# A change to a kernel

A Trainium2 kernel in Tile for eight cores. Each change is traced through the code before it is run; then its result is given, and at the end why.

## The inputs

From the reference program:

~~~python
kernel_name = 'mk_decoder_postln_d1_seqx_r8_77d78c'
~~~

The reference program's inputs, by name, type and shape, before any split over the cores:

~~~text
x: bfloat16 [64, 128, 128]
ctx_1024: bfloat16 [64, 77, 128]
L0_attn_W_in: bfloat16 [128, 512]
L0_attn_conv_w: bfloat16 [256, 4]
L0_attn_conv_b: bfloat16 [256]
L0_attn_W_x: bfloat16 [256, 96]
L0_attn_W_dt: bfloat16 [64, 256]
L0_attn_b_dt: bfloat16 [256]
L0_attn_A_log: bfloat16 [256, 16]
L0_attn_D: bfloat16 [256]
L0_attn_W_out: bfloat16 [256, 128]
L0_xattn_Wq: bfloat16 [128, 128]
L0_xattn_Wk: bfloat16 [128, 128]
L0_xattn_Wv: bfloat16 [128, 128]
L0_xattn_gru_wih: bfloat16 [384, 128]
L0_xattn_gru_whh: bfloat16 [384, 128]
L0_xattn_gru_bih: bfloat16 [384]
L0_xattn_gru_bhh: bfloat16 [384]
L0_xattn_slot_norm_w: bfloat16 [128]
L0_xattn_input_norm_w: bfloat16 [128]
L0_ffn_Wr: bfloat16 [128, 8]
L0_ffn_br: bfloat16 [8]
L0_ffn_W1: bfloat16 [8, 128, 512]
L0_ffn_W2: bfloat16 [8, 512, 128]
~~~

## The kernel

This version passes the check below.

~~~python
import concourse.bass as bass
import concourse.tile as tile
from concourse import mybir
DT = mybir.dt
F32 = DT.float32
BF = DT.bfloat16
I32 = DT.int32
OP = mybir.AluOpType
AF = mybir.ActivationFunctionType
AX = mybir.AxisListType
PSUM = bass.MemoryType.PSUM
_N_CORES = 8
NB = 8
T = 128
M = 77
GB = 2
NG = NB // GB
GT = GB * T
NS = 16
BIG = 1.0e6
MAGIC = 1597463007.0
def input_shard_spec():
    ax = ("core_a", "core_b", "hbm")
    return {"x": (ax, None, None), "ctx_1024": (ax, None, None)}
def kernel(tc, ins, outs):
    nc = tc.nc
    out = outs[0]
    V, S, P, PE = nc.vector, nc.scalar, nc.gpsimd, nc.tensor
    from contextlib import ExitStack
    with ExitStack() as es:
        es.enter_context(nc.allow_low_precision(reason="bf16 data"))
        cp = es.enter_context(tc.tile_pool(name="const", bufs=1))
        wp = es.enter_context(tc.tile_pool(name="work", bufs=2))
        hp = es.enter_context(tc.tile_pool(name="hstate", bufs=3))
        pg = es.enter_context(tc.tile_pool(name="pgen", bufs=2, space=PSUM))
        pb_ = es.enter_context(tc.tile_pool(name="pscan", bufs=2, space=PSUM))
        py = es.enter_context(tc.tile_pool(name="py", bufs=1, space=PSUM))
        pgate = es.enter_context(tc.tile_pool(name="pgate", bufs=1, space=PSUM))
        pmoe = es.enter_context(tc.tile_pool(name="pmoe", bufs=1, space=PSUM))
        dr = es.enter_context(tc.tile_pool(name="dram", bufs=1, space=bass.MemoryType.DRAM))
        def gen(shape, dtype=F32, name="g"):
            return pg.tile(shape, dtype, name=name, tag="g")
        x_raw = cp.tile([128, NB, 128], BF, name="x_raw")
        nc.sync.dma_start(out=x_raw[:], in_=ins["x"].rearrange("b t c -> t b c"))
        win = cp.tile([128, 512], BF, name="win")
        nc.scalar.dma_start(out=win[:], in_=ins["L0_attn_W_in"][:, :])
        cwb = hp.tile([128, 256, 4], BF, name="cwb", tag="cb")
        nc.gpsimd.dma_start(
            out=cwb[:],
            in_=ins["L0_attn_conv_w"].rearrange("d k -> (d k)").unsqueeze(0).to_broadcast([128, 1024]).rearrange("p (d k) -> p d k", k=4),
        )
        def colload(name, n, eng):
            t = cp.tile([128, n], BF, name="c_" + name)
            eng.dma_start(out=t[:], in_=ins[name].rearrange("(n p) -> p n", p=128))
            t32 = cp.tile([128, n], F32, name="f_" + name)
            V.tensor_copy(t32[:], t[:])
            return t32
        conv_b = colload("L0_attn_conv_b", 2, nc.sync)
        wx = cp.tile([128, 2, 96], BF, name="wx")
        nc.scalar.dma_start(out=wx[:], in_=ins["L0_attn_W_x"].rearrange("(h p) n -> p h n", p=128))
        wdt = cp.tile([64, 256], BF, name="wdt")
        nc.sync.dma_start(out=wdt[:], in_=ins["L0_attn_W_dt"][:, :])
        b_dt = colload("L0_attn_b_dt", 2, nc.scalar)
        alog = cp.tile([128, 2, NS], BF, name="alog")
        nc.sync.dma_start(out=alog[:], in_=ins["L0_attn_A_log"].rearrange("(h p) n -> p h n", p=128))
        Dv = colload("L0_attn_D", 2, nc.scalar)
        wout = cp.tile([128, 2, 128], BF, name="wout")
        nc.sync.dma_start(out=wout[:], in_=ins["L0_attn_W_out"].rearrange("(h p) n -> p h n", p=128))
        ctx = cp.tile([M, NB, 128], BF, name="ctx")
        nc.scalar.dma_start(out=ctx[:], in_=ins["ctx_1024"].rearrange("b m d -> m b d"))
        wsl = colload("L0_xattn_slot_norm_w", 1, nc.sync)
        win_n = colload("L0_xattn_input_norm_w", 1, nc.scalar)
        wq = cp.tile([128, 128], BF, name="wq")
        nc.sync.dma_start(out=wq[:], in_=ins["L0_xattn_Wq"][:, :])
        wk = cp.tile([128, 128], BF, name="wk")
        nc.scalar.dma_start(out=wk[:], in_=ins["L0_xattn_Wk"][:, :])
        wv = cp.tile([128, 128], BF, name="wv")
        nc.sync.dma_start(out=wv[:], in_=ins["L0_xattn_Wv"][:, :])
        wih = cp.tile([128, 3, 128], BF, name="wih")
        nc.scalar.dma_start(out=wih[:], in_=ins["L0_xattn_gru_wih"].rearrange("(g p) d -> p g d", p=128))
        whh = cp.tile([128, 3, 128], BF, name="whh")
        nc.sync.dma_start(out=whh[:], in_=ins["L0_xattn_gru_whh"].rearrange("(g p) d -> p g d", p=128))
        bgr = cp.tile([2, 384], BF, name="bgr")
        nc.scalar.dma_start(out=bgr[0:1, :], in_=ins["L0_xattn_gru_bih"][:].unsqueeze(0))
        nc.scalar.dma_start(out=bgr[1:2, :], in_=ins["L0_xattn_gru_bhh"][:].unsqueeze(0))
        wr = cp.tile([128, 8], BF, name="wr")
        nc.sync.dma_start(out=wr[:], in_=ins["L0_ffn_Wr"][:, :])
        brt = cp.tile([1, 8], BF, name="brt")
        nc.sync.dma_start(out=brt[:], in_=ins["L0_ffn_br"][:].unsqueeze(0))
        w1 = cp.tile([128, 8, 512], BF, name="w1")
        nc.gpsimd.dma_start(out=w1[:], in_=ins["L0_ffn_W1"].rearrange("e h f -> h e f"))
        w2 = cp.tile([128, 8, 4, 128], BF, name="w2")
        nc.gpsimd.dma_start(out=w2[:], in_=ins["L0_ffn_W2"].rearrange("e (c p) d -> p e c d", p=128))
        ones = cp.tile([128, 128], BF, name="ones")
        V.memset(ones[:], 1.0)
        ident = cp.tile([128, 128], BF, name="ident")
        P.affine_select(ident[:], ones[:], pattern=[[-1, 128]], compare_op=OP.is_equal, fill=0.0, base=0, channel_multiplier=1)
        cen = cp.tile([128, 128], BF, name="cen")
        V.tensor_scalar(cen[:], ident[:], 1.0, -1.0 / 128, op0=OP.mult, op1=OP.add)
        ocol = cp.tile([128, 1], BF, name="ocol")
        V.memset(ocol[:], 1.0 / 128)
        onesrow = cp.tile([2, GT], BF, name="onesrow")
        V.memset(onesrow[:], 1.0)
        sel0 = cp.tile([2, GT], BF, name="sel0")
        P.affine_select(sel0[:], onesrow[:], pattern=[[0, GT]], compare_op=OP.is_equal, fill=0.0, base=0, channel_multiplier=1)
        sel1 = cp.tile([2, GT], BF, name="sel1")
        P.affine_select(sel1[:], onesrow[:], pattern=[[0, GT]], compare_op=OP.is_equal, fill=0.0, base=-1, channel_multiplier=1)
        nbig = cp.tile([8, 8, 128], BF, name="nbig")
        V.memset(nbig[:], -BIG)
        nb2 = cp.tile([8, 8, 128], BF, name="nb2")
        P.affine_select(nb2[:], nbig[:], pattern=[[-1, 8], [0, 128]], compare_op=OP.not_equal, fill=0.0, base=0, channel_multiplier=1)
        revi = cp.tile([128, 8], I32, name="revi")
        P.iota(revi[:], pattern=[[-1, 8]], base=8, channel_multiplier=0)
        rev = cp.tile([128, 8], F32, name="rev")
        V.tensor_copy(rev[:], revi[:])
        def newton(out_ap, v, shape, nm):
            yi = wp.tile(shape, I32, name="nwi" + nm)
            V.tensor_scalar(yi[:], v[:].bitcast(I32), -0.5, MAGIC, op0=OP.mult, op1=OP.add)
            y = yi[:].bitcast(F32)
            for it in range(2):
                p = wp.tile(shape, F32, name="nwp%d" % it + nm)
                V.tensor_tensor(p[:], y, y, op=OP.mult)
                q = wp.tile(shape, F32, name="nwq%d" % it + nm)
                V.scalar_tensor_tensor(q[:], p[:], -0.5, v[:], op0=OP.mult, op1=OP.mult)
                if it == 0:
                    y2 = wp.tile(shape, F32, name="nwy" + nm)
                    V.scalar_tensor_tensor(y2[:], q[:], 1.5, y, op0=OP.add, op1=OP.mult)
                    y = y2[:]
                else:
                    V.scalar_tensor_tensor(out_ap, q[:], 1.5, y, op0=OP.add, op1=OP.mult)
        xT = cp.tile([128, NB, 3 + T], BF, name="xT")
        V.memset(xT[:, :, 0:3], 0.0)
        w4 = cp.tile([128, 4, 256], BF, name="w4")
        for k in range(4):
            V.tensor_tensor(w4[:, k, :], win[:, 0:256], cwb[:, :, k], op=OP.mult)
        for c in range(2):
            pt = gen([128, 4, 128], BF)
            for b in range(4):
                PE.transpose(pt[:, b, :], x_raw[:, c * 4 + b, :], ident[:])
            S.copy(xT[:, c * 4:c * 4 + 4, 3:], pt[:])
        negA = cp.tile([128, 2, NS], F32, name="negA")
        S.activation(negA[:], alog[:], AF.Exp)
        V.tensor_scalar(negA[:], negA[:], -1.0, None, op0=OP.mult)
        woc = cp.tile([128, 2, 128], BF, name="woc")
        wsum = cp.tile([128, 2], F32, name="wsum")
        V.tensor_reduce(wsum[:], wout[:], axis=AX.X, op=OP.add)
        V.tensor_scalar(wsum[:], wsum[:], 1.0 / 128, None, op0=OP.mult)
        dg = cp.tile([128, 2, 128], BF, name="dg")
        for h in range(2):
            V.tensor_scalar(woc[:, h, :], wout[:, h, :], wsum[:, h:h + 1], None, op0=OP.subtract)
            V.tensor_scalar(dg[:, h, :], ident[:], Dv[:, h:h + 1], None, op0=OP.mult)
        xb = cp.tile([128, 2, NB, T], BF, name="xb")
        sz = cp.tile([128, 2, NB, T], BF, name="sz")
        for c in range(2):
            bs = slice(c * 4, c * 4 + 4)
            for h in range(2):
                pc = gen([128, 4, T])
                for k in range(4):
                    PE.matmul(pc[:], w4[:, k, h * 128:(h + 1) * 128], xT[:, bs, k:k + T], start=(k == 0), stop=(k == 3))
                S.activation(xb[:, h, bs, :], pc[:], AF.Silu, bias=conv_b[:, h:h + 1])
        for c in range(2):
            bs = slice(c * 4, c * 4 + 4)
            for h in range(2):
                pc = gen([128, 4, T])
                PE.matmul(pc[:], win[:, 256 + h * 128:256 + (h + 1) * 128], xT[:, bs, 3:], start=True, stop=True)
                S.activation(sz[:, h, bs, :], pc[:], AF.Silu)
        wxa = cp.tile([128, 2, 80], BF, name="wxa")
        V.tensor_copy(wxa[:, :, 0:64], wx[:, :, 0:64])
        V.tensor_copy(wxa[:, :, 64:80], wx[:, :, 80:96])
        xd = cp.tile([80, NB, T], BF, name="xd")
        dt = cp.tile([128, 2, NB, T], F32, name="dt")
        dtx = cp.tile([128, 2, NB, T], BF, name="dtx")
        cdram = dr.tile([NB, NS, T], BF, name="cdram")
        Btok = cp.tile([128, NB, NS], BF, name="Btok")
        for c in range(2):
            bs = slice(c * 4, c * 4 + 4)
            px = gen([80, 4, T])
            for h in range(2):
                PE.matmul(px[:], wxa[:, h, :], xb[:, h, bs, :], start=(h == 0), stop=(h == 1))
            V.tensor_copy(xd[:, bs, :], px[:])
            nc.sync.dma_start(out=cdram[bs, :, :].rearrange("b n t -> n b t"), in_=xd[64:80, bs, :])
            for h in range(2):
                pd = gen([128, 4, T])
                PE.matmul(pd[:], wdt[:, h * 128:(h + 1) * 128], xd[0:64, bs, :], start=True, stop=True)
                S.activation(dt[:, h, bs, :], pd[:], AF.Softplus, bias=b_dt[:, h:h + 1])
                V.tensor_tensor(dtx[:, h, bs, :], dt[:, h, bs, :], xb[:, h, bs, :], op=OP.mult)
        pbt = gen([128, NB, NS])
        for b in range(NB):
            for h in range(2):
                PE.matmul(pbt[:, b, :], xb[:, h, b, :], wx[:, h, 64:80], start=(h == 0), stop=(h == 1))
        V.tensor_copy(Btok[:], pbt[:])
        dtxT = cp.tile([128, NB, 2, 128], BF, name="dtxT")
        for b in range(0, NB, 2):
            pt = gen([128, 2, 2, 128], BF)
            for bb in range(2):
                for h in range(2):
                    PE.transpose(pt[:, bb, h, :], dtx[:, h, b + bb, :], ident[:])
            V.tensor_copy(dtxT[:, b:b + 2, :, :], pt[:])
        csq = hp.tile([M, NB, 128], F32, name="csq", tag="bd")
        V.tensor_tensor(csq[:], ctx[:], ctx[:], op=OP.mult)
        cms = cp.tile([M, NB], F32, name="cms")
        V.tensor_reduce(cms[:], csq[:], axis=AX.X, op=OP.add)
        V.tensor_scalar(cms[:], cms[:], 1.0 / 128, 1e-6, op0=OP.mult, op1=OP.add)
        crs = cp.tile([M, NB], F32, name="crs")
        newton(crs[:], cms, [M, NB], "c")
        ctxn = hp.tile([M, NB, 128], BF, name="ctxn", tag="hc")
        V.tensor_tensor(ctxn[:], ctx[:], crs[:].unsqueeze(2).to_broadcast([M, NB, 128]), op=OP.mult)
        cT = cp.tile([128, NB, M + 1], BF, name="cT")
        for c in range(2):
            pt = gen([128, 4, M + 1], BF)
            for b in range(4):
                PE.transpose(pt[:, b, 0:M], ctxn[:, c * 4 + b, :], ident[0:M, 0:M])
            V.tensor_copy(cT[:, c * 4:c * 4 + 4, 0:M], pt[:, :, 0:M])
        pgm = gen([128, 128])
        PE.matmul(pgm[:], wk[:], wq[:], start=True, stop=True)
        gmT = cp.tile([128, 128], BF, name="gmT")
        V.tensor_scalar(gmT[:], pgm[:], win_n[:, 0:1], None, op0=OP.mult)
        wihT = cp.tile([128, 384], BF, name="wihT")
        whhT = cp.tile([128, 384], BF, name="whhT")
        for (w, o) in ((wih, wihT), (whh, whhT)):
            pt = gen([128, 3, 128], BF)
            for g in range(3):
                PE.transpose(pt[:, g, :], w[:, g, :], ident[:])
            V.tensor_copy(o[:].rearrange("p (g d) -> p g d", g=3), pt[:])
        pw = gen([128, 384])
        PE.matmul(pw[:], wv[:], wihT[:], start=True, stop=True)
        wv3 = cp.tile([128, 384], BF, name="wv3")
        V.tensor_scalar(wv3[:], pw[:], win_n[:, 0:1], None, op0=OP.mult)
        wsc = cp.tile([128, 1], F32, name="wsc")
        V.tensor_scalar(wsc[:], wsl[:], float(128 ** -0.5), None, op0=OP.mult)
        KK = cp.tile([128, NB, M + 1], BF, name="KK")
        for c in range(2):
            pk = gen([128, 4, M + 1])
            PE.matmul(pk[:, :, 0:M], gmT[:], cT[:, c * 4:c * 4 + 4, 0:M], start=True, stop=True)
            V.tensor_scalar(KK[:, c * 4:c * 4 + 4, 0:M], pk[:, :, 0:M], wsc[:, 0:1], None, op0=OP.mult)
        V3 = cp.tile([M, NB, 384], BF, name="V3")
        for b in range(NB):
            pv = gen([M, 384])
            PE.matmul(pv[:], cT[:, b, 0:M], wv3[:], start=True, stop=True)
            V.tensor_copy(V3[:, b, :], pv[:])
        dA = []
        for c in range(2):
            dac = cp.tile([128, 2, 4, NS, T], BF, name="dA%d" % c)
            for h in range(2):
                P.memset(dac[:, h, :, :, 0:1], 0.0)
            dA.append(dac)
        def exps(c):
            for h in range(2):
                for n in range(NS):
                    S.activation(dA[c][:, h, :, n, 1:], dt[:, h, c * 4:c * 4 + 4, 1:], AF.Exp, scale=negA[:, h, n:n + 1])
        def layernorm_fm(pc, name, eps):
            c_sb = wp.tile([128, GT], BF, name="lnc")
            S.copy(c_sb[:], pc[:])
            rbc = rms_bc(c_sb, eps)
            o = wp.tile([128, GT], BF, name=name)
            V.tensor_tensor(o[:], c_sb[:], rbc[:], op=OP.mult)
            return o
        def rms_bc(s, eps):
            sq = wp.tile([128, GT], BF, name="sq")
            V.tensor_tensor(sq[:], s[:], s[:], op=OP.mult)
            pm = gen([128, GB])
            for b in range(GB):
                PE.matmul(pm[:, b:b + 1], sq[:, b * T:(b + 1) * T], ocol[:], start=True, stop=True)
            v = wp.tile([128, GB], F32, name="rv")
            V.tensor_scalar(v[:], pm[:], eps, None, op0=OP.add)
            rs = wp.tile([128, GB], BF, name="rs")
            newton(rs[:], v, [128, GB], "r")
            return bcast(rs, 128)
        def bcast(rs, m):
            pr = gen([m, GT])
            for b in range(GB):
                PE.matmul(pr[:, b * T:(b + 1) * T], rs[:, b:b + 1].to_broadcast([128, m]), ident[:], start=True, stop=True)
            return pr
        for g in range(NG):
            c = g * GB // 4
            b0 = g * GB
            if b0 % 4 == 0:
                exps(c)
            bsl = slice(b0, b0 + GB)
            bds, cbs = [], []
            for bb in range(GB):
                bd = hp.tile([128, NS, T], BF, name="bd")
                P.affine_select(bd[:], Btok[:, b0 + bb, :].unsqueeze(2).to_broadcast([128, NS, T]), pattern=[[0, NS], [-1, T]],
                                compare_op=OP.is_equal, fill=0.0, base=0, channel_multiplier=1)
                bds.append(bd)
                cb = hp.tile([128, NS, T], BF, name="cb")
                nc.sync.dma_start(out=cb[:].rearrange("p n t -> p (n t)"),
                                  in_=cdram[b0 + bb].rearrange("n t -> (n t)").unsqueeze(0).to_broadcast([128, NS * T]))
                cbs.append(cb)
            yp = py.tile([128, 2, GB, T], F32, name="yp")
            for h in range(2):
                PE.matmul(yp[:, h], dg[:, h, :], xb[:, h, bsl, :], start=True, stop=False, skip_group_check=True)
                for q in range(4):
                    hc = hp.tile([128, GB, 4, T], BF, name="hc")
                    for bb in range(GB):
                        pb = pb_.tile([128, 4, T], F32, name="pb")
                        PE.matmul(pb[:], dtxT[:, b0 + bb, h, :], bds[bb][:, q * 4:q * 4 + 4, :], start=True, stop=True)
                        hs = hp.tile([128, 4, T], BF, name="hs")
                        V.tensor_tensor_scan(hs[:].rearrange("p n t -> p (n t)"),
                                             dA[c][:, h, (b0 + bb) % 4, q * 4:q * 4 + 4, :].rearrange("p n t -> p (n t)"),
                                             pb[:].rearrange("p n t -> p (n t)"), 0.0, op0=OP.mult, op1=OP.add)
                        V.tensor_tensor(hc[:, bb], hs[:], cbs[bb][:, q * 4:q * 4 + 4, :], op=OP.mult)
                    for n in range(4):
                        PE.matmul(yp[:, h], ident[:], hc[:, :, n, :], start=False, stop=(q == 3 and n == 3), skip_group_check=True)
            og = wp.tile([128, 2, GB, T], BF, name="og")
            V.tensor_tensor(og[:], yp[:], sz[:, :, bsl, :], op=OP.mult)
            pc = gen([128, GT])
            PE.matmul(pc[:], cen[:], xT[:, bsl, 3:], start=True, stop=False)
            for h in range(2):
                PE.matmul(pc[:], woc[:, h, :], og[:, h], start=False, stop=(h == 1))
            x1 = layernorm_fm(pc, "x1", 1e-5)
            s = x1
            for it in range(3):
                g1 = pgate.tile([128, 2, GT], F32, name="g1")
                g2 = pgate.tile([128, 2, GT], F32, name="g2")
                for k in range(2):
                    PE.matmul(g1[:, k], bgr[:, k * 128:(k + 1) * 128], onesrow[:], start=(k == 0), stop=False, skip_group_check=True)
                    PE.matmul(g1[:, k], whhT[:, k * 128:(k + 1) * 128], s[:], start=False, stop=False, skip_group_check=True)
                PE.matmul(g2[:, 0], bgr[:, 256:384], sel0[:], start=True, stop=False, skip_group_check=True)
                PE.matmul(g2[:, 1], bgr[:, 256:384], sel1[:], start=False, stop=False, skip_group_check=True)
                PE.matmul(g2[:, 1], whhT[:, 256:384], s[:], start=False, stop=True, skip_group_check=True)
                rbc = rms_bc(s, 1e-6)
                sn = wp.tile([128, GT], BF, name="sn")
                V.tensor_tensor(sn[:], s[:], rbc[:], op=OP.mult)
                psc = gen([M, GB, T])
                for bb in range(GB):
                    PE.matmul(psc[:, bb, :], KK[:, b0 + bb, 0:M], sn[:, bb * T:(bb + 1) * T], start=True, stop=True)
                nmx = wp.tile([M, GB], F32, name="nmx")
                V.tensor_reduce(nmx[:], psc[:], axis=AX.X, op=OP.max, negate=True)
                ex = wp.tile([M, GB, T], BF, name="ex")
                zs = wp.tile([M, GB], F32, name="zs")
                for bb in range(GB):
                    S.activation(ex[:, bb, :], psc[:, bb, :], AF.Exp, bias=nmx[:, bb:bb + 1], accum_out=zs[:, bb:bb + 1])
                rz = wp.tile([M, GB], F32, name="rz")
                V.reciprocal(rz[:], zs[:])
                rzb = wp.tile([M, GB], BF, name="rzb")
                V.tensor_copy(rzb[:], rz[:])
                pS = gen([128, GB])
                for bb in range(GB):
                    PE.matmul(pS[:, bb:bb + 1], ex[:, bb, :], rzb[:, bb:bb + 1], start=True, stop=True)
                sse = wp.tile([128, GB], F32, name="sse")
                V.tensor_scalar(sse[:], pS[:], 1e-6, None, op0=OP.add)
                rS = wp.tile([128, GB], BF, name="rS")
                V.reciprocal(rS[:], sse[:])
                pr = bcast(rS, M)
                at = wp.tile([M, GB, T], BF, name="at")
                for bb in range(GB):
                    V.scalar_tensor_tensor(at[:, bb, :], ex[:, bb, :], rz[:, bb:bb + 1], pr[:, bb * T:(bb + 1) * T], op0=OP.mult, op1=OP.mult)
                for bb in range(GB):
                    bt = slice(bb * T, (bb + 1) * T)
                    for k in range(2):
                        PE.matmul(g1[:, k, bt], V3[:, b0 + bb, k * 128:(k + 1) * 128], at[:, bb, :], start=False, stop=True, skip_group_check=True)
                    PE.matmul(g2[:, 0, bt], V3[:, b0 + bb, 256:384], at[:, bb, :], start=False, stop=False, skip_group_check=True)
                th = wp.tile([128, 2, GT], BF, name="th")
                S.activation(th[:], g1[:], AF.Tanh, scale=0.5)
                rrz = wp.tile([128, 2, GT], BF, name="rrz")
                V.tensor_scalar(rrz[:], th[:], 0.5, 0.5, op0=OP.mult, op1=OP.add)
                t1 = wp.tile([128, GT], BF, name="t1")
                V.tensor_tensor(t1[:], g2[:, 1], rrz[:, 0], op=OP.mult)
                PE.matmul(g2[:, 0], ident[:], t1[:], start=False, stop=True, skip_group_check=True)
                nn = wp.tile([128, GT], BF, name="nn")
                S.activation(nn[:], g2[:, 0], AF.Tanh)
                d = wp.tile([128, GT], BF, name="d")
                V.tensor_tensor(d[:], s[:], nn[:], op=OP.subtract)
                e = wp.tile([128, GT], BF, name="e")
                V.tensor_tensor(e[:], d[:], rrz[:, 1], op=OP.mult)
                s2 = wp.tile([128, GT], BF, name="s2")
                V.tensor_tensor(s2[:], e[:], nn[:], op=OP.add)
                s = s2
            pc = gen([128, GT])
            PE.matmul(pc[:], cen[:], x1[:], start=True, stop=False)
            PE.matmul(pc[:], cen[:], s[:], start=False, stop=True)
            x2 = layernorm_fm(pc, "x2", 1e-5)
            pt = gen([128, GB, 128], BF)
            for bb in range(GB):
                PE.transpose(pt[:, bb, :], x2[:, bb * T:(bb + 1) * T], ident[:])
            x2T = wp.tile([128, GB, 128], BF, name="x2T")
            V.tensor_copy(x2T[:], pt[:])
            pl = gen([128, GB, 8])
            for bb in range(GB):
                PE.matmul(pl[:, bb, :], x2[:, bb * T:(bb + 1) * T], wr[:], start=True, stop=False)
                PE.matmul(pl[:, bb, :], ones[0:1, :], brt[:], start=False, stop=True)
            lmx = wp.tile([128, GB], F32, name="lmx")
            V.tensor_reduce(lmx[:], pl[:], axis=AX.X, op=OP.max)
            eq = wp.tile([128, GB, 8], F32, name="eq")
            V.tensor_tensor(eq[:], pl[:], lmx[:].unsqueeze(2).to_broadcast([128, GB, 8]), op=OP.is_equal)
            er = wp.tile([128, GB, 8], F32, name="er")
            V.tensor_tensor(er[:], eq[:], rev[:].unsqueeze(1).to_broadcast([128, GB, 8]), op=OP.mult)
            em = wp.tile([128, GB], F32, name="em")
            V.tensor_reduce(em[:], er[:], axis=AX.X, op=OP.max)
            oh = wp.tile([128, GB, 8], BF, name="oh")
            V.tensor_tensor(oh[:], er[:], em[:].unsqueeze(2).to_broadcast([128, GB, 8]), op=OP.is_equal)
            mp = wp.tile([128, GB], F32, name="mp")
            S.activation(mp[:], lmx[:], AF.Tanh, scale=0.5)
            V.tensor_scalar(mp[:], mp[:], 0.5, 0.5, op0=OP.mult, op1=OP.add)
            po = gen([8, GB, 128], BF)
            for bb in range(GB):
                PE.transpose(po[:, bb, :], oh[:, bb, :], ident[:])
            ohT = wp.tile([8, GB, 128], BF, name="ohT")
            V.tensor_copy(ohT[:], po[:])
            pO = pgate.tile([128, GB, 128], F32, name="pO", tag="g1")
            for e_ in range(8):
                for f in range(0, 4, 2):
                    ph = pmoe.tile([128, 2, GT], F32, name="ph")
                    for ff in range(2):
                        PE.matmul(ph[:, ff], nb2[:, e_, :], ohT[:], start=True, stop=False)
                        PE.matmul(ph[:, ff], w1[:, e_, (f + ff) * 128:(f + ff + 1) * 128], x2[:], start=False, stop=True)
                    gl = wp.tile([128, 2, GT], BF, name="gl")
                    S.activation(gl[:], ph[:], AF.Gelu)
                    for ff in range(2):
                        for bb in range(GB):
                            PE.matmul(pO[:, bb, :], gl[:, ff, bb * T:(bb + 1) * T], w2[:, e_, f + ff, :],
                                      start=(e_ == 0 and f + ff == 0 and bb == 0), stop=(e_ == 7 and f + ff == 3), skip_group_check=True)
            r3 = wp.tile([128, GB, 128], F32, name="r3")
            st = wp.tile([128, GB, 6], F32, name="st")
            mv = wp.tile([128, GB, 2], F32, name="mv")
            for bb in range(GB):
                V.scalar_tensor_tensor(r3[:, bb, :], pO[:, bb, :], mp[:, bb:bb + 1], x2T[:, bb, :], op0=OP.mult, op1=OP.add)
                V.bn_stats(st[:, bb, :], r3[:, bb, :])
                V.bn_aggr(mv[:, bb, :], st[:, bb, :])
            v3 = wp.tile([128, GB], F32, name="v3")
            V.tensor_scalar(v3[:], mv[:, :, 1], 1e-5, None, op0=OP.add)
            rs3 = wp.tile([128, GB], F32, name="rs3")
            newton(rs3[:], v3, [128, GB], "r")
            mine = wp.tile([128, GB, 128], BF, name="mine")
            for bb in range(GB):
                V.tensor_scalar(mine[:, bb, :], r3[:, bb, :], mv[:, bb, 0:1], rs3[:, bb:bb + 1], op0=OP.subtract, op1=OP.mult)
            every = wp.tile([128, 8, GT], BF, name="every")
            ev = every[:]
            with tc.collective(replica_groups=[list(range(8))], shared_outs=[ev], sems=1) as cc:
                (recv,) = cc.sems
                cc.remote_dma_broadcast_einops(ev, mine[:].rearrange("p b d -> p (b d)"), remote_sem=recv, repeat="R p f -> S p R f")
                cc.wait_inc(recv, 16, acquire=[ev])
            for bb in range(GB):
                (nc.sync if bb else nc.scalar).dma_start(
                    out=out.rearrange("(r g b) t d -> g b t r d", r=8, g=NG)[g, bb],
                    in_=every[:, :, bb * 128:(bb + 1) * 128],
                )
~~~

## The check

Each version is built for the chip and then run in the instruction-level simulator with its race detector on. The run must end, and the outputs must be finite and agree with the reference within bounds. A version can fail by a data race, a semaphore race, a deadlock, NaN or inf, wrong values, a read of memory that it has not written, or a refusal by the build. The simulator fills memory that was never written with NaN and refuses most reads of bytes that still belong to an earlier tile. Tile gives a tile its slot at its first write; tiles of one tag take their slots in the order in which the code first writes them, while other ready work may be reordered; a deadlock over slots is found when the kernel is built.

## Change 1, to the kernel above

~~~diff
--- before.py
+++ after.py
@@ -33,64 +33,69 @@
         wp = es.enter_context(tc.tile_pool(name="work", bufs=2))
         hp = es.enter_context(tc.tile_pool(name="hstate", bufs=3))
         pg = es.enter_context(tc.tile_pool(name="pgen", bufs=2, space=PSUM))
-        pb_ = es.enter_context(tc.tile_pool(name="pscan", bufs=2, space=PSUM))
+        pb_ = es.enter_context(tc.tile_pool(name="pscan", bufs=3, space=PSUM))
         py = es.enter_context(tc.tile_pool(name="py", bufs=1, space=PSUM))
         pgate = es.enter_context(tc.tile_pool(name="pgate", bufs=1, space=PSUM))
-        pmoe = es.enter_context(tc.tile_pool(name="pmoe", bufs=1, space=PSUM))
         dr = es.enter_context(tc.tile_pool(name="dram", bufs=1, space=bass.MemoryType.DRAM))
         def gen(shape, dtype=F32, name="g"):
             return pg.tile(shape, dtype, name=name, tag="g")
+        q_sp, q_act, q_pool = nc.sync, nc.scalar, nc.gpsimd
         x_raw = cp.tile([128, NB, 128], BF, name="x_raw")
-        nc.sync.dma_start(out=x_raw[:], in_=ins["x"].rearrange("b t c -> t b c"))
+        q_sp.dma_start(out=x_raw[:, 0:4, :], in_=ins["x"][0:4].rearrange("b t c -> t b c"))
         win = cp.tile([128, 512], BF, name="win")
-        nc.scalar.dma_start(out=win[:], in_=ins["L0_attn_W_in"][:, :])
+        q_act.dma_start(out=win[:], in_=ins["L0_attn_W_in"][:, :])
         cwb = hp.tile([128, 256, 4], BF, name="cwb", tag="cb")
-        nc.gpsimd.dma_start(
+        q_pool.dma_start(
             out=cwb[:],
             in_=ins["L0_attn_conv_w"].rearrange("d k -> (d k)").unsqueeze(0).to_broadcast([128, 1024]).rearrange("p (d k) -> p d k", k=4),
         )
+        q_sp.dma_start(out=x_raw[:, 4:8, :], in_=ins["x"][4:8].rearrange("b t c -> t b c"))
         def colload(name, n, eng):
             t = cp.tile([128, n], BF, name="c_" + name)
             eng.dma_start(out=t[:], in_=ins[name].rearrange("(n p) -> p n", p=128))
             t32 = cp.tile([128, n], F32, name="f_" + name)
             V.tensor_copy(t32[:], t[:])
             return t32
-        conv_b = colload("L0_attn_conv_b", 2, nc.sync)
+        conv_b = colload("L0_attn_conv_b", 2, q_act)
         wx = cp.tile([128, 2, 96], BF, name="wx")
-        nc.scalar.dma_start(out=wx[:], in_=ins["L0_attn_W_x"].rearrange("(h p) n -> p h n", p=128))
-        wdt = cp.tile([64, 256], BF, name="wdt")
-        nc.sync.dma_start(out=wdt[:], in_=ins["L0_attn_W_dt"][:, :])
-        b_dt = colload("L0_attn_b_dt", 2, nc.scalar)
+        q_sp.dma_start(out=wx[:], in_=ins["L0_attn_W_x"].rearrange("(h p) n -> p h n", p=128))
+        wdt = cp.tile([128, 256], BF, name="wdt")
+        V.memset(wdt[64:128, :], 0.0)
+        q_sp.dma_start(out=wdt[0:64, :], in_=ins["L0_attn_W_dt"][:, :])
+        b_dt = colload("L0_attn_b_dt", 2, q_sp)
         alog = cp.tile([128, 2, NS], BF, name="alog")
-        nc.sync.dma_start(out=alog[:], in_=ins["L0_attn_A_log"].rearrange("(h p) n -> p h n", p=128))
-        Dv = colload("L0_attn_D", 2, nc.scalar)
+        q_sp.dma_start(out=alog[:], in_=ins["L0_attn_A_log"].rearrange("(h p) n -> p h n", p=128))
+        Dv = colload("L0_attn_D", 2, q_pool)
+        ctx = cp.tile([M, NB, 128], BF, name="ctx")
+        q_pool.dma_start(out=ctx[:], in_=ins["ctx_1024"].rearrange("b m d -> m b d"))
         wout = cp.tile([128, 2, 128], BF, name="wout")
-        nc.sync.dma_start(out=wout[:], in_=ins["L0_attn_W_out"].rearrange("(h p) n -> p h n", p=128))
-        ctx = cp.tile([M, NB, 128], BF, name="ctx")
-        nc.scalar.dma_start(out=ctx[:], in_=ins["ctx_1024"].rearrange("b m d -> m b d"))
-        wsl = colload("L0_xattn_slot_norm_w", 1, nc.sync)
-        win_n = colload("L0_xattn_input_norm_w", 1, nc.scalar)
+        q_sp.dma_start(out=wout[:], in_=ins["L0_attn_W_out"].rearrange("(h p) n -> p h n", p=128))
+        wsl = colload("L0_xattn_slot_norm_w", 1, q_sp)
+        win_n = colload("L0_xattn_input_norm_w", 1, q_sp)
         wq = cp.tile([128, 128], BF, name="wq")
-        nc.sync.dma_start(out=wq[:], in_=ins["L0_xattn_Wq"][:, :])
+        q_sp.dma_start(out=wq[:], in_=ins["L0_xattn_Wq"][:, :])
         wk = cp.tile([128, 128], BF, name="wk")
-        nc.scalar.dma_start(out=wk[:], in_=ins["L0_xattn_Wk"][:, :])
+        q_sp.dma_start(out=wk[:], in_=ins["L0_xattn_Wk"][:, :])
         wv = cp.tile([128, 128], BF, name="wv")
-        nc.sync.dma_start(out=wv[:], in_=ins["L0_xattn_Wv"][:, :])
+        q_sp.dma_start(out=wv[:], in_=ins["L0_xattn_Wv"][:, :])
         wih = cp.tile([128, 3, 128], BF, name="wih")
-        nc.scalar.dma_start(out=wih[:], in_=ins["L0_xattn_gru_wih"].rearrange("(g p) d -> p g d", p=128))
+        q_sp.dma_start(out=wih[:], in_=ins["L0_xattn_gru_wih"].rearrange("(g p) d -> p g d", p=128))
         whh = cp.tile([128, 3, 128], BF, name="whh")
-        nc.sync.dma_start(out=whh[:], in_=ins["L0_xattn_gru_whh"].rearrange("(g p) d -> p g d", p=128))
-        bgr = cp.tile([2, 384], BF, name="bgr")
-        nc.scalar.dma_start(out=bgr[0:1, :], in_=ins["L0_xattn_gru_bih"][:].unsqueeze(0))
-        nc.scalar.dma_start(out=bgr[1:2, :], in_=ins["L0_xattn_gru_bhh"][:].unsqueeze(0))
+        q_sp.dma_start(out=whh[:], in_=ins["L0_xattn_gru_whh"].rearrange("(g p) d -> p g d", p=128))
+        bgr = cp.tile([128, 384], BF, name="bgr")
+        V.memset(bgr[:], 0.0)
+        q_sp.dma_start(out=bgr[0:1, :], in_=ins["L0_xattn_gru_bih"][:].unsqueeze(0))
+        q_sp.dma_start(out=bgr[1:2, :], in_=ins["L0_xattn_gru_bhh"][:].unsqueeze(0))
         wr = cp.tile([128, 8], BF, name="wr")
-        nc.sync.dma_start(out=wr[:], in_=ins["L0_ffn_Wr"][:, :])
-        brt = cp.tile([1, 8], BF, name="brt")
-        nc.sync.dma_start(out=brt[:], in_=ins["L0_ffn_br"][:].unsqueeze(0))
+        q_sp.dma_start(out=wr[:], in_=ins["L0_ffn_Wr"][:, :])
+        brt = cp.tile([128, 8], BF, name="brt")
+        V.memset(brt[:], 0.0)
+        q_sp.dma_start(out=brt[0:1, :], in_=ins["L0_ffn_br"][:].unsqueeze(0))
         w1 = cp.tile([128, 8, 512], BF, name="w1")
-        nc.gpsimd.dma_start(out=w1[:], in_=ins["L0_ffn_W1"].rearrange("e h f -> h e f"))
         w2 = cp.tile([128, 8, 4, 128], BF, name="w2")
-        nc.gpsimd.dma_start(out=w2[:], in_=ins["L0_ffn_W2"].rearrange("e (c p) d -> p e c d", p=128))
+        def late_loads():
+            q_sp.dma_start(out=w1[:], in_=ins["L0_ffn_W1"].rearrange("e h f -> h e f"))
+            q_sp.dma_start(out=w2[:], in_=ins["L0_ffn_W2"].rearrange("e (c p) d -> p e c d", p=128))
         ones = cp.tile([128, 128], BF, name="ones")
         V.memset(ones[:], 1.0)
         ident = cp.tile([128, 128], BF, name="ident")
@@ -99,16 +104,23 @@
         V.tensor_scalar(cen[:], ident[:], 1.0, -1.0 / 128, op0=OP.mult, op1=OP.add)
         ocol = cp.tile([128, 1], BF, name="ocol")
         V.memset(ocol[:], 1.0 / 128)
-        onesrow = cp.tile([2, GT], BF, name="onesrow")
-        V.memset(onesrow[:], 1.0)
-        sel0 = cp.tile([2, GT], BF, name="sel0")
-        P.affine_select(sel0[:], onesrow[:], pattern=[[0, GT]], compare_op=OP.is_equal, fill=0.0, base=0, channel_multiplier=1)
-        sel1 = cp.tile([2, GT], BF, name="sel1")
-        P.affine_select(sel1[:], onesrow[:], pattern=[[0, GT]], compare_op=OP.is_equal, fill=0.0, base=-1, channel_multiplier=1)
-        nbig = cp.tile([8, 8, 128], BF, name="nbig")
-        V.memset(nbig[:], -BIG)
-        nb2 = cp.tile([8, 8, 128], BF, name="nb2")
-        P.affine_select(nb2[:], nbig[:], pattern=[[-1, 8], [0, 128]], compare_op=OP.not_equal, fill=0.0, base=0, channel_multiplier=1)
+        rows = cp.tile([128, 3, GT], BF, name="rows")
+        rone = cp.tile([128, GT], BF, name="rone")
+        V.memset(rone[:], 1.0)
+        P.affine_select(rows[:, 0, :], rone[:], pattern=[[0, GT]], compare_op=OP.is_equal, fill=0.0, base=0, channel_multiplier=1)
+        P.affine_select(rows[:, 1, :], rone[:], pattern=[[0, GT]], compare_op=OP.is_equal, fill=0.0, base=-1, channel_multiplier=1)
+        V.tensor_tensor(rows[:, 2, :], rows[:, 0, :], rows[:, 1, :], op=OP.add)
+        onesrow, sel0, sel1 = rows[:, 2, :], rows[:, 0, :], rows[:, 1, :]
+        nbig = hp.tile([128, 8, 128], BF, name="nbig", tag="bd")
+        nb2 = cp.tile([128, 8, 128], BF, name="nb2")
+        V.memset(nb2[:], 0.0)
+        V.memset(nbig[0:8], -BIG)
+        P.affine_select(nb2[0:8], nbig[0:8], pattern=[[-1, 8], [0, 128]], compare_op=OP.not_equal, fill=0.0, base=0, channel_multiplier=1)
+        ohs = []
+        for i in range(2):
+            t = cp.tile([128, GB, 128], BF, name="oh%d" % i)
+            V.memset(t[:], 0.0)
+            ohs.append(t)
         revi = cp.tile([128, 8], I32, name="revi")
         P.iota(revi[:], pattern=[[-1, 8]], base=8, channel_multiplier=0)
         rev = cp.tile([128, 8], F32, name="rev")
@@ -117,17 +129,15 @@
             yi = wp.tile(shape, I32, name="nwi" + nm)
             V.tensor_scalar(yi[:], v[:].bitcast(I32), -0.5, MAGIC, op0=OP.mult, op1=OP.add)
             y = yi[:].bitcast(F32)
-            for it in range(2):
-                p = wp.tile(shape, F32, name="nwp%d" % it + nm)
-                V.tensor_tensor(p[:], y, y, op=OP.mult)
-                q = wp.tile(shape, F32, name="nwq%d" % it + nm)
-                V.scalar_tensor_tensor(q[:], p[:], -0.5, v[:], op0=OP.mult, op1=OP.mult)
-                if it == 0:
-                    y2 = wp.tile(shape, F32, name="nwy" + nm)
-                    V.scalar_tensor_tensor(y2[:], q[:], 1.5, y, op0=OP.add, op1=OP.mult)
-                    y = y2[:]
-                else:
-                    V.scalar_tensor_tensor(out_ap, q[:], 1.5, y, op0=OP.add, op1=OP.mult)
+            t = wp.tile(shape, F32, name="nwt" + nm)
+            V.tensor_tensor(t[:], y, y, op=OP.mult)
+            p = wp.tile(shape, F32, name="nwp" + nm)
+            V.tensor_tensor(p[:], t[:], v[:], op=OP.mult)
+            q = wp.tile(shape, F32, name="nwq" + nm)
+            V.tensor_scalar(q[:], p[:], 0.375, -1.25, op0=OP.mult, op1=OP.add)
+            w = wp.tile(shape, F32, name="nww" + nm)
+            V.tensor_tensor(w[:], q[:], p[:], op=OP.mult)
+            V.scalar_tensor_tensor(out_ap, w[:], 1.875, y, op0=OP.add, op1=OP.mult)
         xT = cp.tile([128, NB, 3 + T], BF, name="xT")
         V.memset(xT[:, :, 0:3], 0.0)
         w4 = cp.tile([128, 4, 256], BF, name="w4")
@@ -138,9 +148,6 @@
             for b in range(4):
                 PE.transpose(pt[:, b, :], x_raw[:, c * 4 + b, :], ident[:])
             S.copy(xT[:, c * 4:c * 4 + 4, 3:], pt[:])
-        negA = cp.tile([128, 2, NS], F32, name="negA")
-        S.activation(negA[:], alog[:], AF.Exp)
-        V.tensor_scalar(negA[:], negA[:], -1.0, None, op0=OP.mult)
         woc = cp.tile([128, 2, 128], BF, name="woc")
         wsum = cp.tile([128, 2], F32, name="wsum")
         V.tensor_reduce(wsum[:], wout[:], axis=AX.X, op=OP.add)
@@ -164,26 +171,31 @@
                 pc = gen([128, 4, T])
                 PE.matmul(pc[:], win[:, 256 + h * 128:256 + (h + 1) * 128], xT[:, bs, 3:], start=True, stop=True)
                 S.activation(sz[:, h, bs, :], pc[:], AF.Silu)
-        wxa = cp.tile([128, 2, 80], BF, name="wxa")
+        wxa = cp.tile([128, 2, 128], BF, name="wxa")
+        V.memset(wxa[:, :, 80:128], 0.0)
         V.tensor_copy(wxa[:, :, 0:64], wx[:, :, 0:64])
         V.tensor_copy(wxa[:, :, 64:80], wx[:, :, 80:96])
-        xd = cp.tile([80, NB, T], BF, name="xd")
+        xd = cp.tile([128, NB, T], BF, name="xd")
         dt = cp.tile([128, 2, NB, T], F32, name="dt")
         dtx = cp.tile([128, 2, NB, T], BF, name="dtx")
         cdram = dr.tile([NB, NS, T], BF, name="cdram")
         Btok = cp.tile([128, NB, NS], BF, name="Btok")
         for c in range(2):
             bs = slice(c * 4, c * 4 + 4)
-            px = gen([80, 4, T])
+            px = gen([128, 4, T])
             for h in range(2):
                 PE.matmul(px[:], wxa[:, h, :], xb[:, h, bs, :], start=(h == 0), stop=(h == 1))
             V.tensor_copy(xd[:, bs, :], px[:])
             nc.sync.dma_start(out=cdram[bs, :, :].rearrange("b n t -> n b t"), in_=xd[64:80, bs, :])
+        sp_last = None
+        for c in range(2):
+            bs = slice(c * 4, c * 4 + 4)
             for h in range(2):
                 pd = gen([128, 4, T])
-                PE.matmul(pd[:], wdt[:, h * 128:(h + 1) * 128], xd[0:64, bs, :], start=True, stop=True)
-                S.activation(dt[:, h, bs, :], pd[:], AF.Softplus, bias=b_dt[:, h:h + 1])
+                PE.matmul(pd[:], wdt[:, h * 128:(h + 1) * 128], xd[:, bs, :], start=True, stop=True)
+                sp_last = S.activation(dt[:, h, bs, :], pd[:], AF.Softplus, bias=b_dt[:, h:h + 1])
                 V.tensor_tensor(dtx[:, h, bs, :], dt[:, h, bs, :], xb[:, h, bs, :], op=OP.mult)
+        late_loads()
         pbt = gen([128, NB, NS])
         for b in range(NB):
             for h in range(2):
@@ -222,6 +234,9 @@
             for g in range(3):
                 PE.transpose(pt[:, g, :], w[:, g, :], ident[:])
             V.tensor_copy(o[:].rearrange("p (g d) -> p g d", g=3), pt[:])
+        V.tensor_scalar(whhT[:, 256:384], whhT[:, 256:384], 0.5, None, op0=OP.mult)
+        bgh = cp.tile([128, 128], BF, name="bgh")
+        V.tensor_scalar(bgh[:], bgr[:, 256:384], 0.5, None, op0=OP.mult)
         pw = gen([128, 384])
         PE.matmul(pw[:], wv[:], wihT[:], start=True, stop=True)
         wv3 = cp.tile([128, 384], BF, name="wv3")
@@ -238,26 +253,34 @@
             pv = gen([M, 384])
             PE.matmul(pv[:], cT[:, b, 0:M], wv3[:], start=True, stop=True)
             V.tensor_copy(V3[:, b, :], pv[:])
+        negA = cp.tile([128, 2, NS], F32, name="negA")
+        na = S.activation(negA[:], alog[:], AF.Exp)
+        V.tensor_scalar(negA[:], negA[:], -1.0, None, op0=OP.mult)
         dA = []
         for c in range(2):
             dac = cp.tile([128, 2, 4, NS, T], BF, name="dA%d" % c)
             for h in range(2):
                 P.memset(dac[:, h, :, :, 0:1], 0.0)
             dA.append(dac)
+        def after(a, b):
+            tc.add_manual_dep(a.ins, b.ins.name, mybir.DependencyInfo(mybir.DependencyClass.NoSync, mybir.DependencyReason.DATA), reason="order")
         def exps(c):
             for h in range(2):
                 for n in range(NS):
-                    S.activation(dA[c][:, h, :, n, 1:], dt[:, h, c * 4:c * 4 + 4, 1:], AF.Exp, scale=negA[:, h, n:n + 1])
+                    e_ = S.activation(dA[c][:, h, :, n, 1:], dt[:, h, c * 4:c * 4 + 4, 1:], AF.Exp, scale=negA[:, h, n:n + 1])
+                    if h == 0 and n == 0:
+                        after(e_, sp_last)
+            return e_
         def layernorm_fm(pc, name, eps):
+            sq = wp.tile([128, GT], BF, name="sq")
+            S.activation(sq[:], pc[:], AF.Square)
             c_sb = wp.tile([128, GT], BF, name="lnc")
             S.copy(c_sb[:], pc[:])
-            rbc = rms_bc(c_sb, eps)
+            rbc = rms_from_sq(sq, eps, 128)
             o = wp.tile([128, GT], BF, name=name)
             V.tensor_tensor(o[:], c_sb[:], rbc[:], op=OP.mult)
             return o
-        def rms_bc(s, eps):
-            sq = wp.tile([128, GT], BF, name="sq")
-            V.tensor_tensor(sq[:], s[:], s[:], op=OP.mult)
+        def rms_from_sq(sq, eps, m):
             pm = gen([128, GB])
             for b in range(GB):
                 PE.matmul(pm[:, b:b + 1], sq[:, b * T:(b + 1) * T], ocol[:], start=True, stop=True)
@@ -265,7 +288,7 @@
             V.tensor_scalar(v[:], pm[:], eps, None, op0=OP.add)
             rs = wp.tile([128, GB], BF, name="rs")
             newton(rs[:], v, [128, GB], "r")
-            return bcast(rs, 128)
+            return bcast(rs, m)
         def bcast(rs, m):
             pr = gen([m, GT])
             for b in range(GB):
@@ -314,27 +337,29 @@
                 g1 = pgate.tile([128, 2, GT], F32, name="g1")
                 g2 = pgate.tile([128, 2, GT], F32, name="g2")
                 for k in range(2):
-                    PE.matmul(g1[:, k], bgr[:, k * 128:(k + 1) * 128], onesrow[:], start=(k == 0), stop=False, skip_group_check=True)
+                    PE.matmul(g1[:, k], bgr[:, k * 128:(k + 1) * 128], onesrow, start=(k == 0), stop=False, skip_group_check=True)
                     PE.matmul(g1[:, k], whhT[:, k * 128:(k + 1) * 128], s[:], start=False, stop=False, skip_group_check=True)
-                PE.matmul(g2[:, 0], bgr[:, 256:384], sel0[:], start=True, stop=False, skip_group_check=True)
-                PE.matmul(g2[:, 1], bgr[:, 256:384], sel1[:], start=False, stop=False, skip_group_check=True)
+                PE.matmul(g2[:, 0], bgr[:, 256:384], sel0, start=True, stop=False, skip_group_check=True)
+                PE.matmul(g2[:, 1], bgh[:], sel1, start=False, stop=False, skip_group_check=True)
                 PE.matmul(g2[:, 1], whhT[:, 256:384], s[:], start=False, stop=True, skip_group_check=True)
-                rbc = rms_bc(s, 1e-6)
-                sn = wp.tile([128, GT], BF, name="sn")
-                V.tensor_tensor(sn[:], s[:], rbc[:], op=OP.mult)
                 psc = gen([M, GB, T])
                 for bb in range(GB):
-                    PE.matmul(psc[:, bb, :], KK[:, b0 + bb, 0:M], sn[:, bb * T:(bb + 1) * T], start=True, stop=True)
+                    PE.matmul(psc[:, bb, :], KK[:, b0 + bb, 0:M], s[:, bb * T:(bb + 1) * T], start=True, stop=True)
+                sraw = wp.tile([M, GB, T], BF, name="sraw")
+                S.copy(sraw[:], psc[:])
+                sq = wp.tile([128, GT], BF, name="sq")
+                V.tensor_tensor(sq[:], s[:], s[:], op=OP.mult)
+                rbc = rms_from_sq(sq, 1e-6, M)
+                sc = wp.tile([M, GB, T], F32, name="sc")
+                V.tensor_tensor(sc[:].rearrange("m b t -> m (b t)"), sraw[:].rearrange("m b t -> m (b t)"), rbc[:], op=OP.mult)
                 nmx = wp.tile([M, GB], F32, name="nmx")
-                V.tensor_reduce(nmx[:], psc[:], axis=AX.X, op=OP.max, negate=True)
+                V.tensor_reduce(nmx[:], sc[:], axis=AX.X, op=OP.max, negate=True)
                 ex = wp.tile([M, GB, T], BF, name="ex")
                 zs = wp.tile([M, GB], F32, name="zs")
                 for bb in range(GB):
-                    S.activation(ex[:, bb, :], psc[:, bb, :], AF.Exp, bias=nmx[:, bb:bb + 1], accum_out=zs[:, bb:bb + 1])
-                rz = wp.tile([M, GB], F32, name="rz")
-                V.reciprocal(rz[:], zs[:])
+                    S.activation(ex[:, bb, :], sc[:, bb, :], AF.Exp, bias=nmx[:, bb:bb + 1], accum_out=zs[:, bb:bb + 1])
                 rzb = wp.tile([M, GB], BF, name="rzb")
-                V.tensor_copy(rzb[:], rz[:])
+                V.reciprocal(rzb[:], zs[:])
                 pS = gen([128, GB])
                 for bb in range(GB):
                     PE.matmul(pS[:, bb:bb + 1], ex[:, bb, :], rzb[:, bb:bb + 1], start=True, stop=True)
@@ -345,7 +370,7 @@
                 pr = bcast(rS, M)
                 at = wp.tile([M, GB, T], BF, name="at")
                 for bb in range(GB):
-                    V.scalar_tensor_tensor(at[:, bb, :], ex[:, bb, :], rz[:, bb:bb + 1], pr[:, bb * T:(bb + 1) * T], op0=OP.mult, op1=OP.mult)
+                    V.scalar_tensor_tensor(at[:, bb, :], ex[:, bb, :], rzb[:, bb:bb + 1], pr[:, bb * T:(bb + 1) * T], op0=OP.mult, op1=OP.mult)
                 for bb in range(GB):
                     bt = slice(bb * T, (bb + 1) * T)
                     for k in range(2):
@@ -353,19 +378,21 @@
                     PE.matmul(g2[:, 0, bt], V3[:, b0 + bb, 256:384], at[:, bb, :], start=False, stop=False, skip_group_check=True)
                 th = wp.tile([128, 2, GT], BF, name="th")
                 S.activation(th[:], g1[:], AF.Tanh, scale=0.5)
-                rrz = wp.tile([128, 2, GT], BF, name="rrz")
-                V.tensor_scalar(rrz[:], th[:], 0.5, 0.5, op0=OP.mult, op1=OP.add)
                 t1 = wp.tile([128, GT], BF, name="t1")
-                V.tensor_tensor(t1[:], g2[:, 1], rrz[:, 0], op=OP.mult)
+                V.scalar_tensor_tensor(t1[:], th[:, 0], 1.0, g2[:, 1], op0=OP.add, op1=OP.mult)
                 PE.matmul(g2[:, 0], ident[:], t1[:], start=False, stop=True, skip_group_check=True)
+                zz = wp.tile([128, GT], BF, name="zz")
+                V.tensor_scalar(zz[:], th[:, 1], 0.5, 0.5, op0=OP.mult, op1=OP.add)
+                u = wp.tile([128, GT], BF, name="u")
+                V.tensor_tensor(u[:], zz[:], s[:], op=OP.mult)
+                wz = wp.tile([128, GT], BF, name="wz")
+                V.tensor_scalar(wz[:], th[:, 1], -0.5, 0.5, op0=OP.mult, op1=OP.add)
                 nn = wp.tile([128, GT], BF, name="nn")
                 S.activation(nn[:], g2[:, 0], AF.Tanh)
-                d = wp.tile([128, GT], BF, name="d")
-                V.tensor_tensor(d[:], s[:], nn[:], op=OP.subtract)
                 e = wp.tile([128, GT], BF, name="e")
-                V.tensor_tensor(e[:], d[:], rrz[:, 1], op=OP.mult)
+                V.tensor_tensor(e[:], wz[:], nn[:], op=OP.mult)
                 s2 = wp.tile([128, GT], BF, name="s2")
-                V.tensor_tensor(s2[:], e[:], nn[:], op=OP.add)
+                V.tensor_tensor(s2[:], e[:], u[:], op=OP.add)
                 s = s2
             pc = gen([128, GT])
             PE.matmul(pc[:], cen[:], x1[:], start=True, stop=False)
@@ -379,7 +406,7 @@
             pl = gen([128, GB, 8])
             for bb in range(GB):
                 PE.matmul(pl[:, bb, :], x2[:, bb * T:(bb + 1) * T], wr[:], start=True, stop=False)
-                PE.matmul(pl[:, bb, :], ones[0:1, :], brt[:], start=False, stop=True)
+                PE.matmul(pl[:, bb, :], rows[:, 0, 0:128], brt[:], start=False, stop=True)
             lmx = wp.tile([128, GB], F32, name="lmx")
             V.tensor_reduce(lmx[:], pl[:], axis=AX.X, op=OP.max)
             eq = wp.tile([128, GB, 8], F32, name="eq")
@@ -388,20 +415,20 @@
             V.tensor_tensor(er[:], eq[:], rev[:].unsqueeze(1).to_broadcast([128, GB, 8]), op=OP.mult)
             em = wp.tile([128, GB], F32, name="em")
             V.tensor_reduce(em[:], er[:], axis=AX.X, op=OP.max)
-            oh = wp.tile([128, GB, 8], BF, name="oh")
-            V.tensor_tensor(oh[:], er[:], em[:].unsqueeze(2).to_broadcast([128, GB, 8]), op=OP.is_equal)
+            oh = ohs[g % 2]
+            V.tensor_tensor(oh[:, :, 0:8], er[:], em[:].unsqueeze(2).to_broadcast([128, GB, 8]), op=OP.is_equal)
             mp = wp.tile([128, GB], F32, name="mp")
             S.activation(mp[:], lmx[:], AF.Tanh, scale=0.5)
             V.tensor_scalar(mp[:], mp[:], 0.5, 0.5, op0=OP.mult, op1=OP.add)
-            po = gen([8, GB, 128], BF)
+            po = gen([128, GB, 128], BF)
             for bb in range(GB):
                 PE.transpose(po[:, bb, :], oh[:, bb, :], ident[:])
-            ohT = wp.tile([8, GB, 128], BF, name="ohT")
+            ohT = wp.tile([128, GB, 128], BF, name="ohT")
             V.tensor_copy(ohT[:], po[:])
-            pO = pgate.tile([128, GB, 128], F32, name="pO", tag="g1")
+            pO = pb_.tile([128, GB, 128], F32, name="pO", tag="pb")
             for e_ in range(8):
                 for f in range(0, 4, 2):
-                    ph = pmoe.tile([128, 2, GT], F32, name="ph")
+                    ph = pb_.tile([128, 2, GT], F32, name="ph", tag="pb")
                     for ff in range(2):
                         PE.matmul(ph[:, ff], nb2[:, e_, :], ohT[:], start=True, stop=False)
                         PE.matmul(ph[:, ff], w1[:, e_, (f + ff) * 128:(f + ff + 1) * 128], x2[:], start=False, stop=True)
~~~

### Trace

1. Hunks, in order.
   - `pscan` goes from 2 to 3 bufs and `pmoe` is removed.
   - Loads move between queues, and `x_raw` is loaded in two halves.
   - `wdt`, `bgr`, `brt`, `xd`, `wxa` and `nb2` are widened to 128 rows or columns with zero fill. `w1`/`w2` load later.
   - `rows` replaces `onesrow`/`sel0`/`sel1`. `nbig` moves to `hp` tag `bd`. `ohs` holds two persistent one-hot tiles.
   - `newton` becomes one third-order step.
   - `negA` moves later, and the softplus loop is split off.
   - `whhT[:, 256:384]` is halved and `bgh` is new. `after` adds a manual edge.
   - `layernorm_fm` squares on ScalarE. Scores are normalised after the matmul.
   - `rzb` replaces `rz`, and the GRU tail is rewritten.
   - `pO` and `ph` now use tag `pb`.

2. PSUM banks. Before: `g` 2, `pb` 2, `yp` 1, `g1`+`g2` 2, `ph` 1, total 8. After: 2 + 3 + 1 + 2 = 8. `pb` is 4·128·4 = 2048 bytes, `ph` is 2·256·4 = 2048, and `pO` is 1024, so each fits one bank. The sum fits exactly.

3. Can `pO` and `ph` starve each other in the three `pb` slots? The first write of `ph` number 0 precedes the first write of `pO`, because `pO` is written only from `gl`.
   - First trips: ph0 takes slot A, pO takes B, ph1 takes C. ph2 needs a slot, and A is free once `S.activation(gl[:], ph[:], AF.Gelu)` has read ph0. ph3 then takes C after ph1's Gelu.
   - A middle trip, ph8, again alternates between A and C. The last, ph15, does the same while B stays with `pO` until the `r3` reads.
   - A strict ring would give ph3 slot B and hang. Slots are allocated from a free pool, however, so the released slot is the one handed out.
   - At the next group, the first `pb` waits only for Gelu or `r3` of the earlier group, neither of which needs the new scan. No cycle appears.

4. Accumulation bits in those banks. The Trainium skill's PSUM page says a start clears the written-bits of the whole bank on the quadrants written.
   - `pO` starts once, at `e_ == 0`, `f + ff == 0`, `bb == 0`; bb=1 then finds clear bits and overwrites.
   - In `ph`, ff=1 starts only after the ff=0 pair has finished, so no open partial sum is lost.
   - The `g1`/`g2` starts are unchanged: `start=(k == 0)`, and one start for `g2`.

5. `pgen` with two slots. In an iteration, `psc` is held until `S.copy(sraw[:], psc[:])`; `pm` takes the other slot, and `pr` comes after either is freed. `sraw` needs only `psc`, and `v` needs only `pm`. `pS` and the second `pr` follow in sequence. In `layernorm_fm`, `pc` is released by Square and copy, neither waiting for `pm`. No wait closes on itself.

6. Zero-filled operands: is any row unwritten or non-finite?
   - `wdt[64:128]` is memset and `wdt[0:64]` loaded. `xd` rows 64 to 79 hold C, and rows 80 to 127 come from `V.memset(wxa[:, :, 80:128], 0.0)`. All are finite, and rows from 64 up meet zero weights.
   - `bgr` and `brt` are memset before their row loads, and Tile orders the overlapping writes.
   - `rows[:, 0]` is one on partition 0, `rows[:, 1]` on partition 1, and `rows[:, 2]` is their sum. The old K=2 and K=1 products are reproduced.
   - `nb2` is cleared, then rows 0 to 7 are written from `nbig[0:8]`, the only part of `nbig` written or read.
   - `ohs` tiles are memset in full, and only columns 0:8 change later. `po` is [128,2,128], fully transposed, so `ohT` is full.

7. Tags and names. `nbig` is 2048 bytes per partition under `bd`, where `csq` and `bd` take 4096. Its last reader is the `nb2` select, so its slot returns early. `oh0` and `oh1` have distinct names, as the `c_` tiles made from one variable `t` do.

8. `newton`: p = v·y², q = 0.375p − 1.25, w = q·p, output y(1.875 + w). That is y(15/8 − 10p/8 + 3p²/8), the cubic inverse-root step. An initial error near 3.4% leaves about 2.5·0.034³ ≈ 1e-4, below bf16 rounding. `yi` stays the tile behind `y` until the last line, and each intermediate has its own tag.

9. Scores. `rs` scales a token, so (KKᵀs)·rs equals KKᵀ(s·rs). `bcast(rs, M)` gives [77,256] and `sc` is [77,2,128] flattened the same way. One input, `rbc`, is in PSUM, which VectorE allows. The bf16 `sraw` rounding is comparable to the removed rounding of `sn`. Softmax then reads SBUF `sc`, fully written.

10. `rzb` is a bf16 [M,1] scalar of `scalar_tensor_tensor`. The Trainium skill's VectorE page says such an operand may be any 1-, 2- or 4-byte dtype, converted on load. The value now cancels consistently against `pS`, built from the same `rzb`.

11. GRU. `g2[:, 1]` holds half of hₙ, through `bgh` and the halved `whhT`. `t1` = (th+1)·hₙ/2 = r·hₙ, with only `g2` in PSUM. `zz` = z, `u` = z·s, `wz` = 1−z, and s2 = (1−z)n + z·s, equal to the old n + z(s−n). The scaling of `whhT` follows its copy and precedes the group loop.

12. Does `after(e_, sp_last)` create a cycle? The author's wording puts the Exp after the last Softplus, both on ScalarE, and `sp_last` does not read `dA`. Read the other way round, the first Exp of each c reads `dt[:, 0, ...]` while `sp_last` writes `dt[:, 1, 4:8]`, which are disjoint. No data path closes a cycle in either direction. `negA` is still written before `exps` is called.

13. Late loads: `w1` and `w2` are filled by `late_loads()` before the group loop, the only reader. The two halves of `x_raw` together cover batches 0 to 7.

14. SBUF growth. `nbig` leaves (−2048); `rows`/`rone` against the old rows add 512; `ohs` add 1024; `bgh` and `wxa` add about 450. The doubled work tiles add roughly 2 KiB net. The total grows by about 2 KiB to an estimated 190 to 200 KiB of about 208, so space is not the likely failure.

15. Weighing. No fault survives the trace. The riskiest new access is `pO` sharing tag `pb` with sixteen `ph` tiles per group. It is closed by the Gelu read that releases each `ph`, together with free-pool slots. The manual edge and the approximate space total leave a smaller doubt. The forecast is that the version passes.

Verdict before the run: it passes the check (chance of passing: 84 in 100).

### Result

The version was refused by the build.

~~~text
ValueError: Not enough space for pool "hstate" with 33 kb per partition, max_allocated=0 in MemoryType.SB. There was 32.125 kb per partition left
Pool allocated at kernel.py:41
~~~

## Trying a fix

The message says that "hstate" asks for 33 kb per partition and 32.125 kb are left, so 0.875 kb are missing. The 33 kb are three slots of `cb` 4096, `bd` 4096, `hc` 2048 and `hs` 1024 bytes, unchanged by the change. What grew is `work`: `sraw`, `sc`, `zz`, `u` and `wz` add 3072 bytes, while `rrz`, `sn`, `d` and small tiles free about 2176, all doubled: 1792 more. `const` shrinks by only 64, since `rone`, `ohs`, `bgh` and `wxa` use up what `nbig` freed. A repair must free at least 896 bytes. `x_raw` holds 2048 in `const` for the whole kernel, yet its last readers are the early transposes into `pt`. Under `hc`, whose slots are 2048 bytes, it costs nothing and leaves every value unchanged.

~~~diff
--- before.py
+++ after.py
@@ -41,5 +41,5 @@
             return pg.tile(shape, dtype, name=name, tag="g")
         q_sp, q_act, q_pool = nc.sync, nc.scalar, nc.gpsimd
-        x_raw = cp.tile([128, NB, 128], BF, name="x_raw")
+        x_raw = hp.tile([128, NB, 128], BF, name="x_raw", tag="hc")
         q_sp.dma_start(out=x_raw[:, 0:4, :], in_=ins["x"][0:4].rearrange("b t c -> t b c"))
         win = cp.tile([128, 512], BF, name="win")
~~~

Moving `x_raw` leaves 34.125 kb for the unchanged 33 kb, a spare of 1.125 kb. `x_raw`, `ctxn` and the first `hc` can take three separate slots; later ones wait only for early transposes, so no slot cycle arises. PSUM use stays at eight banks. What remains is a fault that the space refusal hid, chiefly the manual edge or the `pb` slots shared by `pO` and `ph`; both look sound, so passing is likely. Chance of passing: 86 in 100.

The patched version passed the check.

The build now finds room for `hstate`, and the patched version meets the race and value checks; it was not run on a chip. The patch cures the fault and drops no part of the change. It gives up one thing: `x_raw` now shares three `hc` slots with `ctxn` and `hc`, so a later `hc` may wait for the early transposes. The try's "later ones wait only for early transposes" is too narrow: a later `hc` also waits for the matmuls that read an earlier `hc`, as it did before the patch. By its size and early last reads, `w4` in `const` would be another place.

## Why change 1 failed

The rule is the builder's own capacity check: every SBUF pool must fit per partition, each tag counted at its largest tile times its bufs. The Trainium skill's SBUF page gives about 208 KiB usable. Before the change only about 832 bytes were free, so the unchanged kernel fitted; a growth of 1728 bytes did not.

On a chip. The build refuses this version, so no program exists and nothing reaches a chip.

The trace in hindsight. Step 14 went wrong: "an estimated 190 to 200 KiB of about 208, so space is not the likely failure". Its growth of about 2 KiB was fair (1728 bytes recounted), but the base total was never added, though every shape is printed. Summed with 32-byte padding, `const` is 142240 bytes, of which the two `dA` tiles are 65536; `work` is 18848 × 2 = 37696; `hstate` is 33792. The sum is 213728, above the roughly 208 KiB usable. The unchanged kernel comes to 212000, just below. The message has the same sign.

Step 2 did the exact sum for PSUM, and SBUF got only an estimate. Step 7 noted that `nbig` fits under `bd` but did not look for other short-lived tiles left in `const`, such as `x_raw`. Step 3's slots were not reached in the refused version; the patched version builds and passes with them. Step 15 inherits the error of step 14: it says "No fault survives the trace" and ranks the space total as a smaller doubt, when that total was the fault.

To carry over. When a change makes the SBUF tiles of a kernel grow, add all SBUF pools that are open at the same time in bytes, per tag maximum times bufs, against the roughly 208 KiB usable; a net growth alone does not show that the kernel still fits until the base total is known.
